# A change to a kernel

A Trainium2 kernel in raw Bass. Each change is traced through the code before it is run; then its result is given, and at the end why.

## The inputs

From the reference program:

~~~python
kernel_name = 'mk_gnn_resnorm_d1_gnn_r8_fc685f'
_drawn_inputs = setup_inputs
def setup_inputs(seed: int=0):
    np.random.seed(seed)
    _w = jnp.asarray
    def _rec_inputs():
        import jax
        import jax.numpy as jnp
        _gk = jax.random.key(seed)
        x = -8.776e-05 + 1 * jax.random.normal(jax.random.fold_in(_gk, 1), (6250, 512), jnp.float32)
        src = jax.random.randint(jax.random.fold_in(_gk, 2), (100000,), 0, 6250, jnp.int32)
        dst = jax.random.randint(jax.random.fold_in(_gk, 3), (100000,), 0, 6250, jnp.int32)
        _o = jnp.argsort(dst, stable=True)
        src = src[_o]
        dst = dst[_o]
        return (x, src, dst)
    x, src, dst = _rec_inputs()
    def _L0_gnn_setup():
        import jax, jax.numpy as jnp
        import numpy as np
        N_NODES = 1250
        N_EDGES = 20000
        D_IN = 512
        D_HID = 1024
        key = jax.random.key(seed)
        ks = jax.random.split(key, 8)
        feat = jax.random.normal(ks[0], (N_NODES, D_IN), dtype=jnp.float32)
        W1 = jax.random.normal(ks[1], (D_IN, D_HID), dtype=jnp.float32) * (1.0 / np.sqrt(D_IN))
        b1 = jnp.zeros((D_HID,), dtype=jnp.float32)
        W2 = jax.random.normal(ks[2], (D_HID, D_IN), dtype=jnp.float32) * (1.0 / np.sqrt(D_HID))
        b2 = jnp.zeros((D_IN,), dtype=jnp.float32)
        eps = jnp.zeros((1,), dtype=jnp.float32)
        src = jax.random.randint(ks[3], (N_EDGES,), 0, N_NODES, dtype=jnp.int32)
        dst = jax.random.randint(ks[4], (N_EDGES,), 0, N_NODES, dtype=jnp.int32)
        return {'feat': feat, 'W1': W1, 'b1': b1, 'W2': W2, 'b2': b2, 'eps': eps, 'src': src, 'dst': dst}
    _L0_gnn_all = _L0_gnn_setup()
    _L0_gnn_in = {k: v for k, v in _L0_gnn_all.items() if k in ('W1', 'b1', 'W2', 'b2', 'eps')}
    del _L0_gnn_all
    return {'x': x, 'src': src, 'dst': dst, 'L0_gnn_W1': _L0_gnn_in['W1'], 'L0_gnn_b1': _L0_gnn_in['b1'], 'L0_gnn_W2': _L0_gnn_in['W2'], 'L0_gnn_b2': _L0_gnn_in['b2'], 'L0_gnn_eps': _L0_gnn_in['eps']}
def setup_inputs(seed=0):
    import zlib
    import numpy as np
    out = dict(_drawn_inputs(seed))
    spreads = {'L0_gnn_b1': (0.0, 0.392), 'L0_gnn_b2': (0.0, 0.27)}
    factors = {}
    for name, (base, spread) in spreads.items():
        noise = np.random.default_rng([zlib.crc32(name.encode()), seed]).standard_normal(out[name].shape)
        drawn = base * np.exp(spread * noise) if base else spread * noise
        out[name] = jnp.asarray(drawn.astype(out[name].dtype))
    for name, factor in factors.items():
        out[name] = (out[name] * factor).astype(out[name].dtype)
    return out
~~~

## The kernel

This version passes the check below.

~~~python
from contextlib import ExitStack
import concourse.bass as bass
from concourse import mybir
F32 = mybir.dt.float32
F32R = mybir.dt.float32r
I32 = mybir.dt.int32
ALU = mybir.AluOpType
ACT = mybir.ActivationFunctionType
AX = mybir.AxisListType
P = 128
N = 6250
E = 100000
D = 512
HID = 1024
TN = 125
TILES = N // TN
GROUPS = TILES // 2
SLOTS = 17
WIN = SLOTS * P
STEPS = 2 * SLOTS
RING = 4
AHEAD = 3
TC = D // P
HC = HID // P
PAIRS = HC // 2
ROW = 160
RP = 125
BLK = E // (ROW * RP)
GT = 125
GTILES = E // GT
WPIECES = 8
LN_EPS = 1e-5
FAR = 1.0e6
assert TN * TILES == N and ROW * RP * BLK == E and GT * GTILES == E
STEP_WINDOW_F32 = 1
STEP_WINDOW_T = 2
STEP_RST = 3
STEP_TABLES = 5
STEP_RST_T = 6
STEP_ONEHOT = 8
STEP_RST_HI = 10
STEP_RST_LO = 11
OUT_STEPS = 13
Z_STEP = (9, 15)
SQRT_STEP = (12, 18)
NORM_STEP = (15, 21)
RELU_STEP = (19, 24, 29, 34)
HLO_STEP = (20, 25, 30, 35)
def build(nc, x, src, dst, W1, b1, W2, b2, eps, out):
    neigh = nc.dram_tensor("neigh", (N, D), F32, kind="Internal").ap()
    one_src = nc.dram_tensor("one_src", (TILES + AHEAD, WIN), I32, kind="Internal").ap()
    one_dst = nc.dram_tensor("one_dst", (TILES + AHEAD, WIN), I32, kind="Internal").ap()
    with ExitStack() as ctx:
        def sb(name, shape, dt):
            return ctx.enter_context(nc.sbuf_tensor(name, shape, dt))
        def pb(name, shape):
            return ctx.enter_context(nc.psum_tensor(name, shape, F32))
        def sem(name):
            return ctx.enter_context(nc.semaphore(name))
        w1 = [sb(f"w1_{s}", [P, TC, HID], F32R) for s in ("hi", "lo")]
        w2 = [sb(f"w2_{s}", [P, HC, D], F32R) for s in ("hi", "lo")]
        wstage = sb("wstage", [P, 2, HID], F32)
        raw = sb("raw", [P, SLOTS, D], F32)
        msg = [sb(f"msg_{s}", [P, RING, D], F32R) for s in ("hi", "lo")]
        onehot = sb("onehot", [P, 2, SLOTS, TN], F32R)
        xt = sb("xt", [P, 4, D], F32)
        rst = sb("rst", [P, 2, D], F32)
        rstT = [sb(f"rstT_{s}", [P, 2, TC, 2 * TN], F32R) for s in ("hi", "lo")]
        hfull = sb("hfull", [P, 2, 2, 2 * TN], F32)
        hT = [sb(f"hT_{s}", [P, HC, 2 * TN], F32R) for s in ("hi", "lo")]
        z = sb("z", [P, 2, D], F32)
        b2b = sb("b2b", [P, D], F32)
        b1c = sb("b1c", [P, HC], F32)
        onepe = sb("onepe", [P, 2], F32)
        epsln = sb("epsln", [P, 1], F32)
        ident = sb("ident", [P, P], F32)
        iota_row = sb("iota_row", [P, P], F32)
        iota_col = sb("iota_col", [P, 1], F32)
        first_node = sb("first_node", [P, TILES + AHEAD], F32)
        first_node_col = sb("first_node_col", [P, 1], F32)
        ones = sb("ones", [P, 1], F32)
        win = sb("win", [P, 4, 2, P], I32)
        winf = sb("winf", [P, 2, P], F32)
        idx = sb("idx", [P, 4, SLOTS], I32)
        place = sb("place", [P, 4, SLOTS], F32)
        moments = sb("moments", [P, 2, 6], F32)
        meanvar = sb("meanvar", [P, 2, 2], F32)
        std = sb("std", [P, 2], F32)
        rstd = sb("rstd", [P, 2], F32)
        below = sb("below", [P, BLK, TILES], F32)
        lastf = sb("lastf", [P, BLK], F32)
        boundary = sb("boundary", [P, 4], F32)
        rowidx = sb("rowidx", [P, 1], I32)
        rowdst = sb("rowdst", [P, ROW], I32)
        rowcmp = sb("rowcmp", [P, ROW], F32)
        runs = sb("runs", [1, TILES + 1], F32)
        startf = sb("startf", [1, TILES + AHEAD], F32)
        start = sb("start", [1, TILES + AHEAD], I32)
        runlen = sb("runlen", [1, TILES], F32)
        verdict = sb("verdict", [P, 8], F32)
        flag = sb("flag", [1, 1], I32)
        before = raw[:, :, :].rearrange("p s d -> p (s d)")
        dsti = before[0:RP, 0:BLK * (ROW + 1)].bitcast(I32).rearrange("p (b j) -> p b j", b=BLK)
        falls = before[0:RP, 1024:1024 + BLK * ROW].rearrange("p (b j) -> p b j", b=BLK)
        acc = [pb(f"acc{i}", [P, D]) for i in range(2)]
        tables = pb("tables", [P, D])
        turned = pb("turned", [P, TC, P])
        hp = [pb(f"hp{i}", [P, 2, 2 * TN]) for i in range(2)]
        y = [pb(f"y{i}", [P, D]) for i in range(2)]
        s_iota = sem("s_iota")
        s_const = sem("s_const")
        s_small = sem("s_small")
        s_dst = sem("s_dst")
        s_prep = sem("s_prep")
        s_prep_pe = sem("s_prep_pe")
        s_rowdst = sem("s_rowdst")
        s_flag = sem("s_flag")
        s_wload = [sem(f"s_wload{i}") for i in range(2)]
        s_whi = sem("s_whi")
        s_wlo = sem("s_wlo")
        s_win = [sem(f"s_win{i}") for i in range(4)]
        s_winf = sem("s_winf")
        s_winT = sem("s_winT")
        s_idx = sem("s_idx")
        s_place = sem("s_place")
        s_onehot = sem("s_onehot")
        s_gather = [sem(f"s_gather{k}") for k in range(SLOTS)]
        s_mhi = sem("s_mhi")
        s_mlo = sem("s_mlo")
        s_seg = sem("s_seg")
        s_x = [sem(f"s_x{i}") for i in range(4)]
        s_rst = sem("s_rst")
        s_turn = sem("s_turn")
        s_rhi = sem("s_rhi")
        s_rlo = sem("s_rlo")
        s_mm1 = sem("s_mm1")
        s_relu = sem("s_relu")
        s_hhi = sem("s_hhi")
        s_hlo = sem("s_hlo")
        s_y = sem("s_y")
        s_z1 = sem("s_z1")
        s_z2 = sem("s_z2")
        s_mom = sem("s_mom")
        s_mv = sem("s_mv")
        s_std = sem("s_std")
        s_rstd = sem("s_rstd")
        s_norm = sem("s_norm")
        s_store = [sem(f"s_store{i}") for i in range(2)]
        g_dve = sem("g_dve")
        g_pool = sem("g_pool")
        g_zero = sem("g_zero")
        g_table = sem("g_table")
        g_edge = sem("g_edge")
        g_got = sem("g_got")
        g_pe = sem("g_pe")
        g_put = sem("g_put")
        g_step = sem("g_step")
        block = ctx.enter_context(nc.Block())
        def wait_apart(eng, signal, value):
            value = value if type(value) is int else eng.to_reg(value)
            eng.wait_ge(s_flag, 1)
            eng.wait_ge(signal, value)
        def run_groups(group):
            for g in range(3):
                group(g, 2 * g % 4, 2 * g // 4)
            def pair(it):
                group(2 * it + 1, 2, it)
                group(2 * it + 2, 0, it + 1)
            return pair
        @block.sync
        def _(sp):
            rows = dst.rearrange("(b q j) -> q b j", b=BLK, q=RP)
            sp.dma_start(dsti[:, :, 0:ROW], rows).then_inc(s_dst, 16)
            nxt = dst.rearrange("(r j) -> r j", j=ROW)
            with nc.allow_non_contiguous_dma(reason="one element of each row of dst"):
                for b in range(BLK):
                    n = RP if b < BLK - 1 else RP - 1
                    sp.dma_start(dsti[0:n, b, ROW:ROW + 1],
                                 nxt[b * RP + 1:b * RP + 1 + n, 0:1]).then_inc(s_dst, 16)
                sp.dma_start(dsti[RP - 1:RP, BLK - 1, ROW:ROW + 1],
                             nxt[BLK * RP - 1:BLK * RP, ROW - 1:ROW]).then_inc(s_dst, 16)
            sp.dma_start(onepe[:, 0:1], eps.partition_broadcast(P)).then_inc(s_small, 16)
            sp.dma_start(b2b[:, :], b2.partition_broadcast(P)).then_inc(s_small, 16)
            with nc.allow_non_contiguous_dma(reason="the bias of the hidden layer, one a partition"):
                sp.dma_start(b1c[:, :], b1.rearrange("(c p) -> p c", p=P)).then_inc(s_small, 16)
            def load_x(t, slot):
                sp.dma_start(xt[0:TN, slot, :], x[bass.ds(t * TN, TN), :]).then_inc(s_x[slot], 16)
            def load_weights(q):
                if q >= 2:
                    sp.wait_ge(s_wlo, q - 1)
                if q < TC:
                    piece = W1[q * P:(q + 1) * P, :]
                    sp.dma_start(wstage[:, q % 2, :], piece).then_inc(s_wload[q % 2], 16)
                else:
                    j = 2 * (q - TC)
                    piece = W2[j * P:(j + 2) * P, :].rearrange("(c p) n -> p c n", p=P)
                    room = wstage[:, q % 2, :].rearrange("p (c n) -> p c n", c=2)
                    sp.dma_start(room, piece).then_inc(s_wload[q % 2], 16)
            for q in range(2):
                load_weights(q)
            for t in range(4):
                load_x(t, t)
            def main(window_of):
                def load_window(t, slot):
                    s_rows, d_rows = window_of(t)
                    sp.dma_start(win[0:SLOTS, slot, 0, :], s_rows).then_inc(s_win[slot], 16)
                    sp.dma_start(win[0:SLOTS, slot, 1, :], d_rows).then_inc(s_win[slot], 16)
                for t in range(AHEAD):
                    load_window(t, t)
                for q in range(2, WPIECES):
                    load_weights(q)
                def group(g, res, lap):
                    T0 = 2 * g
                    for i in range(2):
                        T = T0 + i
                        slot = (res + i + 3) % 4
                        if not (type(T) is int and T == 0):
                            sp.wait_ge(s_winf, T)
                        load_window(T + 3, slot)
                        if i == 0 and not (type(g) is int and g < 2):
                            for F, f in ((T0 - 4, 0), (T0 - 3, 1)):
                                sp.wait_ge(s_z1, F + 1)
                                load_x(F + 4, (res + f) % 4)
                                sp.wait_ge(s_norm, F + 1)
                                store(F, f)
                def store(F, f):
                    sp.dma_start(out[bass.ds(F * TN, TN), :], z[0:TN, f, :]).then_inc(s_store[f], 16)
                pair = run_groups(group)
                with sp.Fori(1, GROUPS // 2) as it:
                    pair(it)
                for F in range(TILES - 4, TILES):
                    sp.wait_ge(s_norm, F + 1)
                    store(F, F % 2)
                for f in range(2):
                    sp.wait_ge(s_store[f], 16 * TILES // 2)
                for slot in range(4):
                    n = len(range(slot, TILES + AHEAD, 4))
                    sp.wait_ge(s_win[slot], 32 * n)
            def window_of_edges(t):
                at = sp.value_load(start[0:1, bass.ds(t, 1)], min_val=0, max_val=E - WIN)
                return tuple(a[bass.ds(at, WIN)].rearrange("(k p) -> k p", p=P) for a in (src, dst))
            def window_of_nodes(t):
                return tuple(a[bass.ds(t, 1), :].rearrange("a (k p) -> (a k) p", p=P)
                             for a in (one_src, one_dst))
            sp.wait_ge(s_flag, 1)
            general = sp.value_load(flag[0:1, 0:1], min_val=0, max_val=1)
            with sp.If(general > 0):
                with nc.allow_non_contiguous_dma(reason="an edge a partition"):
                    with sp.Fori(0, GTILES) as t:
                        sp.wait_ge(g_step, t + 1)
                        sp.dma_start(rowidx[0:GT, :], src[bass.ds(t * GT, GT)].rearrange("(p a) -> p a", a=1)
                                     ).then_inc(g_edge, 16)
                        sp.dma_start(rowdst[0:GT, 0:1], dst[bass.ds(t * GT, GT)].rearrange("(p a) -> p a", a=1)
                                     ).then_inc(g_edge, 16)
                sp.wait_ge(g_table, 32)
                main(window_of_nodes)
            with sp.Else():
                main(window_of_edges)
        @block.gpsimd
        def _(pool):
            pool.iota(iota_row[:, :], [[1, P]], base=0, channel_multiplier=0,
                      allow_small_or_imprecise_dtypes=True).then_inc(s_iota, 1)
            pool.iota(iota_col[:, :], [[0, 1]], base=0, channel_multiplier=1,
                      allow_small_or_imprecise_dtypes=True).then_inc(s_iota, 1)
            pool.iota(first_node[:, :], [[TN, TILES + AHEAD]], base=0, channel_multiplier=0,
                      allow_small_or_imprecise_dtypes=True).then_inc(s_iota, 1)
            pool.iota(first_node_col[:, :], [[0, 1]], base=0, channel_multiplier=TN,
                      allow_small_or_imprecise_dtypes=True).then_inc(s_iota, 1)
            pool.wait_ge(s_prep, PREP_ROWIDX)
            pool.indirect_dma_start(
                out=rowdst[0:TILES, :], out_offset=None, in_=dst.rearrange("(r j) -> r j", j=ROW),
                in_offset=bass.IndirectOffsetOnAxis(ap=rowidx[0:TILES, 0:1], axis=0)).then_inc(s_rowdst, 16)
            def main(table):
                def group(g, res, lap):
                    T0 = 2 * g
                    for i in range(2):
                        T = T0 + i
                        wait_apart(pool, s_idx, T + 1)
                        for k in range(SLOTS):
                            if not (type(T) is int and T == 0):
                                wait_apart(pool, s_mlo, SLOTS * (T - 1) + k + 1)
                            pool.indirect_dma_start(
                                out=raw[:, k, :], out_offset=None, in_=table[:, :],
                                in_offset=bass.IndirectOffsetOnAxis(
                                    ap=idx[:, (res + i) % 4, k:k + 1], axis=0)).then_inc(s_gather[k], 16)
                pair = run_groups(group)
                with pool.Fori(1, GROUPS // 2) as it:
                    pair(it)
            pool.wait_ge(s_flag, 1)
            general = pool.value_load(flag[0:1, 0:1], min_val=0, max_val=1)
            with pool.If(general > 0):
                node = before[0:TILES, 2048:2048 + WIN].bitcast(I32)
                pool.memset(node, 0).then_inc(g_pool, 1)
                pool.wait_ge(g_pool, 1)
                pool.iota(node[:, 0:TN], [[1, TN]], base=0, channel_multiplier=TN).then_inc(g_pool, 1)
                pool.wait_ge(g_pool, 2)
                pool.dma_start(one_src[0:TILES, :], node).then_inc(g_table, 16)
                pool.wait_ge(g_table, 16)
                pool.memset(node[:, TN:WIN], -1000000).then_inc(g_pool, 1)
                pool.wait_ge(g_pool, 3)
                pool.dma_start(one_dst[0:TILES, :], node).then_inc(g_table, 16)
                pool.memset(raw[:, 8, :], 0.0).then_inc(g_pool, 1)
                pool.wait_ge(g_pool, 4)
                pool.wait_ge(g_table, 32)
                for t in (one_src, one_dst):
                    pool.dma_start(t[TILES:TILES + AHEAD, :],
                                   before[0:AHEAD, 8 * D:8 * D + WIN].bitcast(I32)).then_inc(g_zero, 16)
                with pool.Fori(0, TILES) as t:
                    pool.dma_start(neigh[bass.ds(t * TN, TN), :], raw[0:TN, 8, :]).then_inc(g_zero, 16)
                pool.wait_ge(g_zero, 16 * (TILES + 2))
                pool.memset(before[0:1, 0:1], 0.0).then_inc(g_step, 1)
                with pool.Fori(0, GTILES) as t:
                    wait_apart(pool, g_edge, 32 * t + 32)
                    pool.indirect_dma_start(
                        out=raw[0:GT, 0, :], out_offset=None, in_=x[:, :],
                        in_offset=bass.IndirectOffsetOnAxis(ap=rowidx[0:GT, 0:1], axis=0)).then_inc(g_got, 16)
                    pool.indirect_dma_start(
                        out=raw[0:GT, 1, :], out_offset=None, in_=neigh[:, :],
                        in_offset=bass.IndirectOffsetOnAxis(ap=rowdst[0:GT, 0:1], axis=0)).then_inc(g_got, 16)
                    wait_apart(pool, g_dve, 7 * t + 7)
                    pool.indirect_dma_start(
                        out=neigh[:, :], out_offset=bass.IndirectOffsetOnAxis(ap=rowdst[0:GT, 1:2], axis=0),
                        in_=raw[0:GT, 2, :], in_offset=None, bounds_check=N - 1,
                        oob_is_err=False).then_inc(g_put, 16)
                    wait_apart(pool, g_put, 16 * t + 16)
                    pool.memset(before[0:1, 0:1], 0.0).then_inc(g_step, 1)
                main(neigh)
            with pool.Else():
                main(x)
        @block.scalar
        def _(act):
            def cut_weights(q):
                act.wait_ge(s_wload[q % 2], 16 * (q // 2 + 1))
                to = w1[0][:, q, :] if q < TC else \
                    w2[0][:, 2 * (q - TC):2 * (q - TC) + 2, :].rearrange("p c n -> p (c n)")
                act.activation(to, wstage[:, q % 2, :], ACT.Copy).then_inc(s_whi, 1)
            def rst_hi(T, i, half, m_seen, first):
                act.wait_ge(s_turn, T + 1)
                if not first:
                    act.wait_ge(s_mm1, HC * m_seen)
                act.activation(rstT[0][:, half, :, i * TN:(i + 1) * TN], turned[:, :, 0:TN],
                               ACT.Copy).then_inc(s_rhi, 1)
            def relu_pair(m, jp, first):
                act.wait_ge(s_mm1, HC * m + 2 * jp + 2)
                for jj in range(2):
                    j = 2 * jp + jj
                    if not (first and jp < 2):
                        act.wait_ge(s_hlo, PAIRS * m + jp - 1)
                    act.activation(hfull[:, jp % 2, jj, :], hp[jp % 2][:, jj, :], ACT.Relu,
                                   bias=b1c[:, j:j + 1]).then_inc(s_relu, 1)
                act.wait_ge(s_relu, HC * m + 2 * jp + 2)
                if not first:
                    act.wait_ge(s_y, 2 * m)
                act.activation(hT[0][:, 2 * jp:2 * jp + 2, :], hfull[:, jp % 2, :, :],
                               ACT.Copy).then_inc(s_hhi, 1)
            def root(F, f):
                act.wait_ge(s_mv, F + 1)
                act.activation(std[0:TN, f:f + 1], meanvar[0:TN, f, 1:2], ACT.Sqrt,
                               bias=epsln[0:TN, 0:1]).then_inc(s_std, 1)
            def group(g, res, lap):
                T0 = 2 * g
                static = type(g) is int
                half = 0 if res == 0 else 1
                for p in range(STEPS):
                    i, k = p // SLOTS, p % SLOTS
                    T = T0 + i
                    act.wait_ge(s_gather[k], 16 * T + 16)
                    if not (static and SLOTS * T + k < RING):
                        act.wait_ge(s_seg, SLOTS * T + k + 1 - RING)
                    act.activation(msg[0][:, (res + i + k) % RING, :], raw[:, k, :],
                                   ACT.Copy).then_inc(s_mhi, 1)
                    if static and T == 0 and k % 2 == 0 and k // 2 < WPIECES:
                        cut_weights(k // 2)
                    if k == STEP_RST_HI and not (static and T == 0):
                        if i == 0:
                            rst_hi(T - 1, 1, 1 - half, g - 2, static and g < 3)
                        else:
                            rst_hi(T - 1, 0, half, g - 1, static and g < 2)
                    for jp in range(PAIRS):
                        if p == RELU_STEP[jp] and not (static and g < 1):
                            relu_pair(g - 1, jp, static and g == 1)
                        if p == RELU_STEP[jp] - STEPS and not (static and g < 2):
                            relu_pair(g - 2, jp, static and g == 2)
                    for f in range(2):
                        if p == SQRT_STEP[f] and not (static and g < 2):
                            root(T0 - 4 + f, f)
            act.wait_ge(s_small, 48)
            act.wait_ge(s_const, CONSTS)
            pair = run_groups(group)
            with act.Fori(1, GROUPS // 2) as it:
                pair(it)
            last = GROUPS - 1
            relu_pair(last - 1, PAIRS - 1, False)
            rst_hi(TILES - 1, 1, last % 2, last - 1, False)
            for f in range(2):
                root(TILES - 4 + f, f)
            for jp in range(PAIRS):
                relu_pair(last, jp, False)
            for f in range(2):
                root(TILES - 2 + f, f)
        @block.vector
        def _(dve):
            count = [0]
            def link(ins):
                count[0] += 1
                ins.then_inc(s_prep, 1)
                dve.wait_ge(s_prep, count[0])
            dve.memset(ones[:, :], 1.0).then_inc(s_const, 1)
            dve.memset(epsln[:, :], LN_EPS).then_inc(s_const, 1)
            dve.memset(startf[:, :], 0.0).then_inc(s_const, 1)
            dve.memset(runs[:, :], float(E)).then_inc(s_const, 1)
            dve.memset(verdict[:, :], 0.0).then_inc(s_const, 1)
            dve.wait_ge(s_iota, 4)
            dve.tensor_scalar(ident[:, :], iota_row[:, :], iota_col[:, 0:1], None,
                              ALU.is_equal).then_inc(s_const, 1)
            dve.wait_ge(s_dst, 16 * (BLK + 2))
            link(dve.tensor_copy(lastf[0:RP, :], dsti[:, :, ROW - 1]))
            for b in range(BLK):
                link(dve.tensor_scalar(below[0:RP, b, :], first_node[0:RP, 0:TILES], lastf[0:RP, b:b + 1],
                                       None, ALU.is_gt))
            assert count[0] == PREP_BELOW
            dve.wait_ge(s_prep_pe, 1)
            link(dve.tensor_scalar(boundary[0:TILES, 0:1], tables[0:TILES, 0:1], float(BLK * RP - 1), None,
                                   ALU.min))
            link(dve.tensor_copy(rowidx[0:TILES, :], boundary[0:TILES, 0:1]))
            assert count[0] == PREP_ROWIDX
            link(dve.tensor_tensor(falls, dsti[:, :, 0:ROW], dsti[:, :, 1:ROW + 1], ALU.subtract))
            link(dve.tensor_reduce(verdict[0:RP, 0:1], before[0:RP, 1024:1024 + BLK * ROW], AX.X, ALU.max))
            link(dve.tensor_scalar(verdict[0:RP, 1:2], verdict[0:RP, 0:1], 0.0, None, ALU.is_gt))
            dve.wait_ge(s_rowdst, 16)
            link(dve.tensor_scalar(rowcmp[0:TILES, :], rowdst[0:TILES, :], first_node_col[0:TILES, 0:1], None,
                                   ALU.is_lt))
            link(dve.tensor_reduce(boundary[0:TILES, 1:2], rowcmp[0:TILES, :], AX.X, ALU.add))
            link(dve.scalar_tensor_tensor(out=boundary[0:TILES, 2:3], in0=boundary[0:TILES, 0:1],
                                          scalar=float(ROW), in1=boundary[0:TILES, 1:2],
                                          op0=ALU.mult, op1=ALU.add))
            link(dve.tensor_scalar(boundary[0:TILES, 3:4], boundary[0:TILES, 2:3], float(E - WIN), None,
                                   ALU.min))
            assert count[0] == PREP_BOUNDARY
            dve.wait_ge(s_prep_pe, 2)
            link(dve.tensor_copy(runs[0:1, 0:TILES], tables[0:1, 64:64 + TILES]))
            link(dve.tensor_copy(startf[0:1, 0:TILES], tables[0:1, 128:128 + TILES]))
            link(dve.tensor_copy(start[:, :], startf[:, :]))
            link(dve.tensor_tensor(runlen[:, :], runs[:, 1:TILES + 1], startf[:, 0:TILES], ALU.subtract))
            link(dve.tensor_reduce(verdict[0:1, 2:3], runlen[:, :], AX.X, ALU.max))
            link(dve.tensor_scalar(verdict[0:1, 3:4], verdict[0:1, 2:3], float(WIN), None, ALU.is_gt))
            link(dve.tensor_tensor(verdict[0:1, 4:5], tables[0:1, 192:193], verdict[0:1, 3:4], ALU.add))
            link(dve.tensor_scalar(verdict[0:1, 5:6], verdict[0:1, 4:5], 0.5, None, ALU.is_gt))
            dve.tensor_copy(flag[:, :], verdict[0:1, 5:6]).then_inc(s_flag, 1)
            dve.wait_ge(s_small, 48)
            dve.tensor_scalar(onepe[:, 1:2], onepe[:, 0:1], 1.0, None, ALU.add).then_inc(s_const, 1)
            dve.wait_ge(s_const, CONSTS)
            dve.wait_ge(s_flag, 1)
            general = dve.value_load(flag[0:1, 0:1], min_val=0, max_val=1)
            with dve.If(general > 0):
                same = before[0:GT, 3 * D:3 * D + GT]
                copies = before[0:GT, 4 * D:4 * D + GT]
                earlier = before[0:GT, 5 * D:5 * D + GT]
                lower = before[0:GT, 6 * D:6 * D + GT]
                dve.tensor_scalar(lower, iota_row[0:GT, 0:GT], iota_col[0:GT, 0:1], None,
                                  ALU.is_lt).then_inc(g_dve, 1)
                with dve.Fori(0, GTILES) as t:
                    dve.wait_ge(g_edge, 32 * t + 32)
                    dve.wait_ge(g_dve, 7 * t + 1)
                    dve.tensor_copy(boundary[0:GT, 0:1], rowdst[0:GT, 0:1]).then_inc(g_dve, 1)
                    dve.wait_ge(g_dve, 7 * t + 2)
                    dve.tensor_copy(copies, boundary[0:GT, 0:1].to_broadcast([GT, GT])).then_inc(g_dve, 1)
                    dve.wait_ge(g_pe, 2 * t + 1)
                    dve.wait_ge(g_dve, 7 * t + 3)
                    dve.tensor_scalar(same, acc[0][0:GT, 0:GT], boundary[0:GT, 0:1], None,
                                      ALU.is_equal).then_inc(g_dve, 1)
                    dve.wait_ge(g_dve, 7 * t + 4)
                    dve.tensor_tensor(earlier, same, lower, ALU.mult).then_inc(g_dve, 1)
                    dve.wait_ge(g_dve, 7 * t + 5)
                    dve.tensor_reduce(boundary[0:GT, 1:2], earlier, AX.X, ALU.add).then_inc(g_dve, 1)
                    dve.wait_ge(g_dve, 7 * t + 6)
                    dve.scalar_tensor_tensor(out=rowdst[0:GT, 1:2], in0=boundary[0:GT, 1:2], scalar=FAR,
                                             in1=boundary[0:GT, 0:1], op0=ALU.mult,
                                             op1=ALU.add).then_inc(g_dve, 1)
                    dve.wait_ge(g_pe, 2 * t + 2)
                    dve.wait_ge(g_got, 32 * t + 32)
                    dve.wait_ge(g_dve, 7 * t + 7)
                    dve.tensor_tensor(raw[0:GT, 2, :], acc[1][0:GT, :], raw[0:GT, 1, :],
                                      ALU.add).then_inc(g_dve, 1)
            def cut_weights(q):
                dve.wait_ge(s_whi, q + 1)
                if q < TC:
                    to, hi = w1[1][:, q, :], w1[0][:, q, :]
                else:
                    j = 2 * (q - TC)
                    to, hi = (w2[s][:, j:j + 2, :].rearrange("p c n -> p (c n)") for s in (1, 0))
                dve.tensor_tensor(to, wstage[:, q % 2, :], hi.bitcast(F32), ALU.subtract).then_inc(s_wlo, 1)
            def window_f32(T, slot, lap, first=False):
                dve.wait_ge(s_win[slot], 32 * lap + 32)
                if not first:
                    dve.wait_ge(s_winT, T)
                dve.tensor_copy(winf[0:SLOTS, :, :], win[0:SLOTS, slot, :, :]).then_inc(s_winf, 1)
            def window_tables(T, slot):
                dve.wait_ge(s_winT, T + 1)
                dve.tensor_copy(idx[:, slot, :], tables[:, 0:SLOTS]).then_inc(s_idx, 1)
                dve.tensor_scalar(place[:, slot, :], tables[:, SLOTS:2 * SLOTS],
                                  first_node[:, bass.ds(T, 1)], None, ALU.subtract).then_inc(s_place, 1)
            def one_hots(T, i, slot, first=False):
                dve.wait_ge(s_place, T + 1)
                if not first:
                    dve.wait_ge(s_seg, SLOTS * (T - 1))
                dve.tensor_tensor(onehot[:, i, :, :],
                                  iota_row[:, 0:TN].unsqueeze(1).to_broadcast([P, SLOTS, TN]),
                                  place[:, slot, :].unsqueeze(2).to_broadcast([P, SLOTS, TN]),
                                  ALU.is_equal).then_inc(s_onehot, 1)
            def make_rst(T, i, slot, lap, first):
                dve.wait_ge(s_seg, SLOTS * (T + 1))
                dve.wait_ge(s_x[slot], 16 * lap + 16)
                if not first:
                    dve.wait_ge(s_turn, T - 1)
                dve.scalar_tensor_tensor(out=rst[0:TN, i, :], in0=xt[0:TN, slot, :], scalar=onepe[0:TN, 1:2],
                                         in1=acc[i][0:TN, :], op0=ALU.mult, op1=ALU.add).then_inc(s_rst, 1)
            def rst_lo(T, i, half):
                dve.wait_ge(s_rhi, T + 1)
                cols = slice(i * TN, (i + 1) * TN)
                dve.tensor_tensor(rstT[1][:, half, :, cols], turned[:, :, 0:TN],
                                  rstT[0][:, half, :, cols].bitcast(F32), ALU.subtract).then_inc(s_rlo, 1)
            def h_lo(m, jp):
                dve.wait_ge(s_hhi, PAIRS * m + jp + 1)
                dve.tensor_tensor(hT[1][:, 2 * jp:2 * jp + 2, :], hfull[:, jp % 2, :, :],
                                  hT[0][:, 2 * jp:2 * jp + 2, :].bitcast(F32), ALU.subtract).then_inc(s_hlo, 1)
            def residuals(F, f, slot, stores):
                dve.wait_ge(s_y, F + 1)
                if stores is not None:
                    dve.wait_ge(s_store[f], stores)
                dve.scalar_tensor_tensor(out=z[0:TN, f, :], in0=xt[0:TN, slot, :], scalar=2.0,
                                         in1=y[f][0:TN, :], op0=ALU.mult, op1=ALU.add).then_inc(s_z1, 1)
                dve.wait_ge(s_z1, F + 1)
                dve.tensor_tensor(z[0:TN, f, :], z[0:TN, f, :], b2b[0:TN, :], ALU.add).then_inc(s_z2, 1)
                dve.wait_ge(s_z2, F + 1)
                dve.bn_stats(moments[0:TN, f, :], z[0:TN, f, :]).then_inc(s_mom, 1)
                wait_apart(dve, s_mom, F + 1)
                dve.bn_aggr(meanvar[0:TN, f, :], moments[0:TN, f, :]).then_inc(s_mv, 1)
            def normalise(F, f):
                dve.wait_ge(s_std, F + 1)
                dve.reciprocal(rstd[0:TN, f:f + 1], std[0:TN, f:f + 1]).then_inc(s_rstd, 1)
                dve.wait_ge(s_rstd, F + 1)
                dve.tensor_scalar(z[0:TN, f, :], z[0:TN, f, :], meanvar[0:TN, f, 0:1], rstd[0:TN, f:f + 1],
                                  ALU.subtract, ALU.mult).then_inc(s_norm, 1)
            def group(g, res, lap):
                T0 = 2 * g
                static = type(g) is int
                half = 0 if res == 0 else 1
                for p in range(STEPS):
                    i, k = p // SLOTS, p % SLOTS
                    T = T0 + i
                    dve.wait_ge(s_mhi, SLOTS * T + k + 1)
                    at = (res + i + k) % RING
                    dve.tensor_tensor(msg[1][:, at, :], raw[:, k, :], msg[0][:, at, :].bitcast(F32),
                                      ALU.subtract).then_inc(s_mlo, 1)
                    if static and T == 0 and k % 2 == 0 and k // 2 < WPIECES:
                        cut_weights(k // 2)
                    if k == STEP_WINDOW_F32:
                        window_f32(T + 2, (res + i + 2) % 4, lap + (res + i + 2) // 4)
                    if k == STEP_TABLES:
                        window_tables(T + 2, (res + i + 2) % 4)
                    if k == STEP_ONEHOT:
                        one_hots(T + 1, 1 - i, (res + i + 1) % 4, static and T < 1)
                    if k == STEP_RST and not (static and T == 0):
                        make_rst(T - 1, 1 - i, (res + i - 1) % 4, lap + (res + i - 1) // 4, static and T < 3)
                    if k == STEP_RST_LO and not (static and T == 0):
                        rst_lo(T - 1, 1 - i, half if i else 1 - half)
                    for jp in range(PAIRS):
                        if p == HLO_STEP[jp] and not (static and g < 1):
                            h_lo(g - 1, jp)
                        if p == HLO_STEP[jp] - STEPS and not (static and g < 2):
                            h_lo(g - 2, jp)
                    for f in range(2):
                        if p == Z_STEP[f] and not (static and g < 2):
                            residuals(T0 - 4 + f, f, (res + f) % 4,
                                      None if static and g < 3 else 16 * (g - 2))
                        if p == NORM_STEP[f] and not (static and g < 2):
                            normalise(T0 - 4 + f, f)
            for T in range(2):
                window_f32(T, T, 0, T == 0)
                window_tables(T, T)
            one_hots(0, 0, 0, True)
            pair = run_groups(group)
            with dve.Fori(1, GROUPS // 2) as it:
                pair(it)
            last = GROUPS - 1
            h_lo(last - 1, PAIRS - 1)
            make_rst(TILES - 1, 1, (TILES - 1) % 4, (TILES - 1) // 4, False)
            rst_lo(TILES - 1, 1, last % 2)
            for F in range(TILES - 4, TILES):
                if F == TILES - 2:
                    for jp in range(PAIRS):
                        h_lo(last, jp)
                f = F % 2
                residuals(F, f, F % 4, 16 * (F // 2))
                if f == 1:
                    normalise(F - 1, 0)
                    normalise(F, 1)
        @block.tensor
        def _(pe):
            pe.wait_ge(s_prep, PREP_BELOW)
            pe.wait_ge(s_const, CONSTS - 1)
            for b in range(BLK):
                mm = pe.matmul(tables[0:TILES, 0:1], below[0:RP, b, :], ones[0:RP, :],
                               start=(b == 0), stop=(b == BLK - 1))
            mm.then_inc(s_prep_pe, 1)
            pe.wait_ge(s_prep, PREP_BOUNDARY)
            pe.matmul(tables[0:1, 64:64 + TILES], boundary[0:TILES, 2:3], ident[0:TILES, 0:TILES],
                      start=True, stop=True)
            pe.matmul(tables[0:1, 128:128 + TILES], boundary[0:TILES, 3:4], ident[0:TILES, 0:TILES],
                      start=True, stop=True)
            pe.matmul(tables[0:1, 192:193], verdict[0:RP, 1:2], ones[0:RP, :],
                      start=True, stop=True).then_inc(s_prep_pe, 1)
            pe.wait_ge(s_flag, 1)
            general = pe.value_load(flag[0:1, 0:1], min_val=0, max_val=1)
            with pe.If(general > 0):
                same = before[0:GT, 3 * D:3 * D + GT]
                copies = before[0:GT, 4 * D:4 * D + GT]
                with pe.Fori(0, GTILES) as t:
                    pe.wait_ge(g_dve, 7 * t + 3)
                    pe.matmul(acc[0][0:GT, 0:GT], copies, ident[0:GT, 0:GT],
                              start=True, stop=True).then_inc(g_pe, 1)
                    pe.wait_ge(g_dve, 7 * t + 4)
                    pe.wait_ge(g_got, 32 * t + 32)
                    pe.matmul(acc[1][0:GT, :], same, raw[0:GT, 0, :],
                              start=True, stop=True).then_inc(g_pe, 1)
            def window_T(T, first=False):
                if not first:
                    wait_apart(pe, s_place, T)
                wait_apart(pe, s_winf, T + 1)
                for s in range(2):
                    mm = pe.transpose(tables[:, s * SLOTS:(s + 1) * SLOTS], winf[0:SLOTS, s, :],
                                      ident[0:SLOTS, 0:SLOTS])
                mm.then_inc(s_winT, 1)
            def rst_T(T, i, first):
                pe.wait_ge(s_rst, T + 1)
                if not first:
                    pe.wait_ge(s_rlo, T)
                for c in range(TC):
                    mm = pe.transpose(turned[:, c, 0:TN], rst[0:TN, i, c * P:(c + 1) * P],
                                      ident[0:TN, 0:TN])
                mm.then_inc(s_turn, 1)
            def layer1(m, half, first):
                for n in range(HC * TC * 3):
                    j, c, term = n // (TC * 3), n // 3 % TC, n % 3
                    jp, jj = j // 2, j % 2
                    if n == 0:
                        pe.wait_ge(s_rlo, 2 * m + 2)
                        if first:
                            pe.wait_ge(s_wlo, WPIECES)
                    if c == 0 and term == 0 and jj == 0 and not (first and jp < 2):
                        pe.wait_ge(s_relu, HC * m + 2 * jp - 2)
                    a, b = ((0, 0), (0, 1), (1, 0))[term]
                    mm = pe.matmul(hp[jp % 2][:, jj, :], w1[a][:, c, j * P:(j + 1) * P], rstT[b][:, half, c, :],
                                   start=(c == 0 and term == 0), stop=(c == TC - 1 and term == 2))
                    if c == TC - 1 and term == 2:
                        mm.then_inc(s_mm1, 1)
                    yield
            def layer2(m, first):
                for n in range(2 * HC * 3):
                    f, j, term = n // (HC * 3), n // 3 % HC, n % 3
                    if j == 0 and term == 0 and not first:
                        pe.wait_ge(s_z1, 2 * m + f - 1)
                    if f == 0 and j % 2 == 0 and term == 0:
                        pe.wait_ge(s_hlo, PAIRS * m + j // 2 + 1)
                    a, b = ((0, 0), (0, 1), (1, 0))[term]
                    mm = pe.matmul(y[f][0:TN, :], hT[a][:, j, f * TN:(f + 1) * TN], w2[b][:, j, :],
                                   start=(j == 0 and term == 0), stop=(j == HC - 1 and term == 2))
                    if j == HC - 1 and term == 2:
                        mm.then_inc(s_y, 1)
                    yield
            def take(work, n):
                for _ in range(n):
                    next(work, None)
            def group(g, res, lap):
                T0 = 2 * g
                static = type(g) is int
                half = 0 if res == 0 else 1
                one = layer1(g - 1, 1 - half, static and g < 2)
                two = layer2(g - 2, static and g < 3)
                n1, n2 = HC * TC * 3, 2 * HC * 3
                rest = STEPS - OUT_STEPS
                for p in range(STEPS):
                    i, k = p // SLOTS, p % SLOTS
                    T = T0 + i
                    if k == 0:
                        pe.wait_ge(s_onehot, T + 1)
                        if not (static and T < 2):
                            pe.wait_ge(s_rst, T - 1)
                    pe.wait_ge(s_mlo, SLOTS * T + k + 1)
                    at = (res + i + k) % RING
                    for s in range(2):
                        mm = pe.matmul(acc[i][0:TN, :], onehot[:, i, k, :], msg[s][:, at, :],
                                       start=(k == 0 and s == 0), stop=(k == SLOTS - 1 and s == 1))
                    mm.then_inc(s_seg, 1)
                    if k == STEP_WINDOW_T:
                        window_T(T + 2)
                    if k == STEP_RST_T and not (static and T == 0):
                        rst_T(T - 1, 1 - i, static and T == 1)
                    if p < OUT_STEPS:
                        if not (static and g < 2):
                            take(two, n2 * (p + 1) // OUT_STEPS - n2 * p // OUT_STEPS)
                    elif not (static and g < 1):
                        q = p - OUT_STEPS
                        take(one, n1 * (q + 1) // rest - n1 * q // rest)
            for T in range(2):
                window_T(T, T == 0)
            pair = run_groups(group)
            with pe.Fori(1, GROUPS // 2) as it:
                pair(it)
            last = GROUPS - 1
            rst_T(TILES - 1, 1, False)
            take(layer2(last - 1, False), 2 * HC * 3)
            take(layer1(last, last % 2, False), HC * TC * 3)
            take(layer2(last, False), 2 * HC * 3)
PREP_BELOW = 1 + BLK
PREP_ROWIDX = PREP_BELOW + 2
PREP_BOUNDARY = PREP_ROWIDX + 3 + 4
CONSTS = 7
_INS = ['x', 'src', 'dst', 'L0_gnn_W1', 'L0_gnn_b1', 'L0_gnn_W2', 'L0_gnn_b2', 'L0_gnn_eps']
def kernel(**inputs):
    import numpy as _np
    import concourse.bacc as _bacc
    from concourse.bass_utils import run_bass_kernel_spmd as _run
    nc = _bacc.Bacc("TRN2", target_bir_lowering=False, num_devices=1)
    arrays, args = {}, []
    for name in _INS:
        a = _np.ascontiguousarray(inputs[name])
        arrays[f"in_{name}_dram"] = a
        args.append(nc.dram_tensor(f"in_{name}_dram", a.shape, mybir.dt.from_np(a.dtype), kind="ExternalInput").ap())
    args.append(nc.dram_tensor("out_dram", (N, D), F32, kind="ExternalOutput").ap())
    build(nc, *args)
    r = _run(nc, [arrays], core_ids=[0])
    return r.results[0]["out_dram"]
~~~

## The check

Each version is built for the chip and then run in the instruction-level simulator with its race detector on. The run must end, and the outputs must be finite and agree with the reference within bounds. A version can fail by a data race, a semaphore race, a deadlock, NaN or inf, wrong values, a read of memory that it has not written, or a refusal by the build. The simulator fills memory that was never written with NaN and refuses most reads of bytes that still belong to an earlier tile.

## Change 1, to the kernel above

~~~diff
--- before.py
+++ after.py
@@ -102,6 +102,9 @@
         before = raw[:, :, :].rearrange("p s d -> p (s d)")
         dsti = before[0:RP, 0:BLK * (ROW + 1)].bitcast(I32).rearrange("p (b j) -> p b j", b=BLK)
         falls = before[0:RP, 1024:1024 + BLK * ROW].rearrange("p (b j) -> p b j", b=BLK)
+        node = before[0:TILES, 4 * D:4 * D + WIN].bitcast(I32)
+        zeros = before[:, 9 * D:9 * D + WIN]
+        same, copies, earlier, lower = (before[0:GT, 15 * D + i * P:15 * D + i * P + GT] for i in range(4))
         acc = [pb(f"acc{i}", [P, D]) for i in range(2)]
         tables = pb("tables", [P, D])
         turned = pb("turned", [P, TC, P])
@@ -289,7 +292,6 @@
             pool.wait_ge(s_flag, 1)
             general = pool.value_load(flag[0:1, 0:1], min_val=0, max_val=1)
             with pool.If(general > 0):
-                node = before[0:TILES, 2048:2048 + WIN].bitcast(I32)
                 pool.memset(node, 0).then_inc(g_pool, 1)
                 pool.wait_ge(g_pool, 1)
                 pool.iota(node[:, 0:TN], [[1, TN]], base=0, channel_multiplier=TN).then_inc(g_pool, 1)
@@ -299,14 +301,14 @@
                 pool.memset(node[:, TN:WIN], -1000000).then_inc(g_pool, 1)
                 pool.wait_ge(g_pool, 3)
                 pool.dma_start(one_dst[0:TILES, :], node).then_inc(g_table, 16)
-                pool.memset(raw[:, 8, :], 0.0).then_inc(g_pool, 1)
+                pool.memset(zeros, 0.0).then_inc(g_pool, 1)
                 pool.wait_ge(g_pool, 4)
                 pool.wait_ge(g_table, 32)
                 for t in (one_src, one_dst):
                     pool.dma_start(t[TILES:TILES + AHEAD, :],
-                                   before[0:AHEAD, 8 * D:8 * D + WIN].bitcast(I32)).then_inc(g_zero, 16)
+                                   zeros[0:AHEAD, :].bitcast(I32)).then_inc(g_zero, 16)
                 with pool.Fori(0, TILES) as t:
-                    pool.dma_start(neigh[bass.ds(t * TN, TN), :], raw[0:TN, 8, :]).then_inc(g_zero, 16)
+                    pool.dma_start(neigh[bass.ds(t * TN, TN), :], zeros[0:TN, 0:D]).then_inc(g_zero, 16)
                 pool.wait_ge(g_zero, 16 * (TILES + 2))
                 pool.memset(before[0:1, 0:1], 0.0).then_inc(g_step, 1)
                 with pool.Fori(0, GTILES) as t:
@@ -317,7 +319,7 @@
                     pool.indirect_dma_start(
                         out=raw[0:GT, 1, :], out_offset=None, in_=neigh[:, :],
                         in_offset=bass.IndirectOffsetOnAxis(ap=rowdst[0:GT, 0:1], axis=0)).then_inc(g_got, 16)
-                    wait_apart(pool, g_dve, 7 * t + 7)
+                    wait_apart(pool, g_dve, 7 * t + 8)
                     pool.indirect_dma_start(
                         out=neigh[:, :], out_offset=bass.IndirectOffsetOnAxis(ap=rowdst[0:GT, 1:2], axis=0),
                         in_=raw[0:GT, 2, :], in_offset=None, bounds_check=N - 1,
@@ -443,7 +445,7 @@
             link(dve.tensor_copy(start[:, :], startf[:, :]))
             link(dve.tensor_tensor(runlen[:, :], runs[:, 1:TILES + 1], startf[:, 0:TILES], ALU.subtract))
             link(dve.tensor_reduce(verdict[0:1, 2:3], runlen[:, :], AX.X, ALU.max))
-            link(dve.tensor_scalar(verdict[0:1, 3:4], verdict[0:1, 2:3], float(WIN), None, ALU.is_gt))
+            link(dve.tensor_scalar(verdict[0:1, 3:4], verdict[0:1, 2:3], 0.0, None, ALU.is_gt))
             link(dve.tensor_tensor(verdict[0:1, 4:5], tables[0:1, 192:193], verdict[0:1, 3:4], ALU.add))
             link(dve.tensor_scalar(verdict[0:1, 5:6], verdict[0:1, 4:5], 0.5, None, ALU.is_gt))
             dve.tensor_copy(flag[:, :], verdict[0:1, 5:6]).then_inc(s_flag, 1)
@@ -453,10 +455,6 @@
             dve.wait_ge(s_flag, 1)
             general = dve.value_load(flag[0:1, 0:1], min_val=0, max_val=1)
             with dve.If(general > 0):
-                same = before[0:GT, 3 * D:3 * D + GT]
-                copies = before[0:GT, 4 * D:4 * D + GT]
-                earlier = before[0:GT, 5 * D:5 * D + GT]
-                lower = before[0:GT, 6 * D:6 * D + GT]
                 dve.tensor_scalar(lower, iota_row[0:GT, 0:GT], iota_col[0:GT, 0:1], None,
                                   ALU.is_lt).then_inc(g_dve, 1)
                 with dve.Fori(0, GTILES) as t:
@@ -614,8 +612,6 @@
             pe.wait_ge(s_flag, 1)
             general = pe.value_load(flag[0:1, 0:1], min_val=0, max_val=1)
             with pe.If(general > 0):
-                same = before[0:GT, 3 * D:3 * D + GT]
-                copies = before[0:GT, 4 * D:4 * D + GT]
                 with pe.Fori(0, GTILES) as t:
                     pe.wait_ge(g_dve, 7 * t + 3)
                     pe.matmul(acc[0][0:GT, 0:GT], copies, ident[0:GT, 0:GT],
~~~

### Trace

1. Hunks, in order.
 - New names: `node` is columns 2048..4223 of `before`, partitions 0..49. `zeros` is 4608..6783, all partitions. `same, copies, earlier, lower` start at 7680, 7808, 7936 and 8064, 125 columns each.
 - Pool: the local `node` goes (same columns). The zero memset grows from slot 8 to `zeros`, and the DMAs to `one_src`, `one_dst` rows 50..52 and to `neigh` read `zeros`.
 - Pool: the wait before the scatter goes from `7 * t + 7` to `7 * t + 8`.
 - Vector: the threshold for `verdict[0:1, 3:4]` goes from WIN to 0.0.
 - Vector and tensor: local `same`, `copies`, `earlier`, `lower` are removed in favour of the shared names.

2. Which branch runs? `runs[50]` is E = 100000 and the `startf` values are at most E-WIN, so the last run length is at least 2176 > 0. `verdict` 3 becomes 1, the sum exceeds 0.5, and `flag` is 1. All four branching engines take the general path, so every line of it needs a trace.

3. Space: `raw` has 17*512 = 8704 columns. The last new view ends at 8064+125 = 8189. Edge tiles use slots 0..2, which are columns 0..1535. `dsti` ends at 805 and `falls` is 1024..1823. `node`, `zeros` and slot 15 are mutually disjoint and disjoint from those. The old data in slots 0..3 is last read in the linked chain before `s_flag`, on which each branching engine waits.

4. Table set-up on gpsimd. The memset of `node` brings `g_pool` to 1, waited on; the iota brings 2, waited on; the DMA to `one_src` follows, and `pool.wait_ge(g_table, 16)` holds the rewrite. The memset of columns 125.. to -1000000 brings 3, waited on, then the DMA to `one_dst`. While that DMA may still be reading `node`, `pool.memset(zeros, 0.0)` runs on other columns. The old slot-8 memset would have touched 4096..4223, inside `node`; that overlap is gone.
   `g_pool` 4 and `g_table` 32 are waited on before the reads of `zeros`. Its 2176 columns are all written, so no unwritten bytes go to rows 50..52. Then `g_zero` reaches 16*52 = 832, waited on in full.

5. Count `g_dve`: `lower` gives 1. An iteration adds boundary copy, `copies`, `same`, `earlier`, reduce, index and sum: seven. At t=0 the sum completes at 8; at t=1 at 15; at t=799 at 5601. So `7 * t + 8` is exactly the completion of the write to `raw[0:GT, 2, :]`. The starting wait `7 * t + 1` also fits (1, 8, ...).

6. Can shared buffers be overwritten early? `copies` at t+1 is written after the vector engine waited on `g_pe` 2t+1, and `same` after 2t+2. PE writes `acc[0]` at t+1 after `g_dve` 7t+10, beyond the reads at t; `acc[1]` after 7t+11. The gathers at t+1 follow `g_edge` 32t+64, which follows `g_step` t+2, which follows `g_put`, which follows the sum, which waited on `g_pe` and `g_got`. `rowidx` and `rowdst` are protected by the same chain. Two DMAs share `g_edge`, but the wait is for both in full, and the next pair cannot start before `g_step`. The same holds for `g_got`.

7. Values. `copies.T @ ident` gives dst[j] in row i, and `same` is symmetric, so `acc[1]` holds the sum of x[src] over edges of equal dst. `lower` is j < i, so only the first edge of a node in a tile keeps its index. Others get at least 1000000 and are dropped by `bounds_check=N - 1`, `oob_is_err=False`. Thus scatter indices are unique in one DMA, as the Trainium skill's page "DMA: Bandwidth & Descriptors" asks. The next gather of `neigh` follows `g_put`, so accumulation across tiles is right.

8. Main pass over nodes. Row T of `one_src` is 125T..125T+124, then zeros; `one_dst` has -1000000 there, giving no one-hot match. Each node row is taken once, from a fully initialised `neigh`. Windows reach t = 52 of 53 rows. SP waits on `g_table` 32, and its last `g_step` wait covers `g_zero`. SP's weight loads from q=2 wait on `s_wlo`, which the first group supplies after windows 0..2 are loaded, so nothing circles.

9. Does the first main gather into slot k collide with set-up readers? Slots 4..13: `g_table` and `g_zero` were waited on by gpsimd. Slot 15: `g_dve` 5601 covers vector and, through `g_pe` 1600, PE. Slot 0 has one weak place: the last `pool.memset(before[0:1, 0:1], 0.0)` raises `g_step` to 801, while SP waits for at most 800. `s_idx` 1 descends from SP's windows and does not need 801. So is that one-word write ordered with the gather into `raw[:, 0, :]`?
   Only program order on gpsimd links them. The page "GPSIMD Engine Reference" says a core finishes its share of one instruction before its next, and partition 0 is core 0's share; it also says a following Pool instruction is no barrier between cores. The gather's descriptors are generated by Pool cores, and first byte is about 1 µs later. A detector demanding a completion wait here would report a race; one that honours issue after the earlier Pool instruction would not. The printed lines do not settle which. No bad value can persist unless the memset lands after the gather, which that latency makes remote.

10. PSUM at the hand-over: PE's first `acc[0]` matmul waits on `s_onehot`, issued by the vector engine after its loop. `tables` was last read before `s_flag`. The memset and iota operands are all SBUF fp32 or int32 views, legal for gpsimd.

11. Weighing. The forced path looks complete: disjoint regions, full zeros and a corrected count. The riskiest new access is the scatter's read of `raw[0:GT, 2, :]`, closed by `wait_apart(pool, g_dve, 7 * t + 8)`. The remaining doubt is the final one-word memset against the first gather, a possible B. The forecast is a pass with moderate confidence.

Verdict before the run: it passes the check (chance of passing: 60 in 100).

### Result

The version failed with a data race.

~~~text
RaceCondition: Single-core race (core 0)
WRITE(raw) without proper synchronization with prior op WRITE(raw) which is Pool instruction #3269, but this WRITE is only synchronized with Pool instructions through #3265. The current op is SDMA packets on SWDGE queue 0 (qPoolDynamic) engines 0,1,2,3,4,5,6,7,8,9,10,11,12,13,14,15 (#2455 on engine 0).
Prior Instruction I-706 :  PL Memset wait:S[g_put]>=R[Pool_tmp_702] out=[dt.float32@raw_set:[[8704, 1], [1, 1]]] mode=Const constant=0  update:S[g_step]++1
Current Instruction I-713 :  PL DMACopy out=[dt.float32@raw_set:[[8704, 128], [1, 512]]] in=[dt.float32@neigh_set:[[512, 6250], [1, 512]], dt.int32@idx_set:[[68, 128], [1, 1]], R[Pool_last_index_711]] queue=qPoolDynamic mode=Copy oob_is_err=True cce_op=AluOpType.bypass single_packet=False ant_dge_precooked=False  update:S[s_gather0]+=16
~~~

## Trying a fix

Step 9 already found this fault: I-706, Pool #3269, is the last one-word memset raising `g_step` to 801, and I-713 is the `s_gather0` write. Forcing `flag` set it off. A completion wait before `main(neigh)` is needed; other `raw` writers are already waited on.

~~~diff
--- before.py
+++ after.py
@@ -327,4 +327,5 @@
                     wait_apart(pool, g_put, 16 * t + 16)
                     pool.memset(before[0:1, 0:1], 0.0).then_inc(g_step, 1)
+                pool.wait_ge(g_step, GTILES + 1)
                 main(neigh)
             with pool.Else():
~~~

One memset precedes the loop and each of the 800 iterations issues one, so `GTILES + 1` is 801, the exact final count. The wait thus covers the last memset before any main gather, and no engine needs a later Pool step to supply that count, so it cannot deadlock. The remaining risk is that the main pass over nodes, not reached before the race, shows a hidden fault or wrong values. Chance of passing: 88 in 100.

The patched version passed the check.

The run confirms that one wait for 801 orders the last memset before the gathers, and that the main pass over `neigh` gives values within bounds; the patched version was not run on a chip. The patch cures the fault, giving up only the overlap with that memset. SP could wait before `main(window_of_nodes)` instead. The forecast's "not reached before the race" is inexact: the racing gather is the main pass's own.

## Why change 1 failed

The deciding rule is that a Pool instruction's completion does not hold back the next one, as the Trainium skill's page "GPSIMD Engine Reference" says; the check accordingly rejects issue order alone. Before the change, `float(WIN)` presumably left `flag` at 0 with these inputs, so the branch was skipped. Chip harm is unclear (not run): a wrong value needs the one-word write to land after the gather's write to the same word, and the gather's first byte takes about 1 µs.

The trace in hindsight. Step 9 is the step that went wrong, although it found the exact pair and the missing 801. It left the matter open with "The printed lines do not settle which" and let step 11 rank a closed access, `wait_apart(pool, g_dve, 7 * t + 8)`, as the riskiest. Step 11's "The forced path looks complete" failed on the same point.

Step 9 leaned on core 0 finishing one share before its next. But the gather's bytes are written by DMA engines, so per-core order shows only when descriptors may be built, not that the memset has landed.

The code pointed to the answer. In the same branch, the `zeros` memset is followed by `pool.wait_ge(g_pool, 4)` before a Pool DMA reads it, and each `node` write before a Pool DMA has its own wait on `g_pool`. Of the memsets there, only the final one signalled a value that nothing awaited; the patched version awaits it.

To carry over. When a change forces a branch that was skipped before, list the last increment of each semaphore in it and find its waiter. A Pool memset followed by a Pool-issued DMA to the same bytes needs a wait on the memset's completion, by Pool itself or by another engine on whose later signal the DMA waits, or an explicit drain on Pool between the two.
